# A change to a kernel

A Trainium2 kernel in raw Bass. Each change is traced through the code before it is run; then its result is given, and at the end why.

## The inputs

From the reference program:

~~~python
kernel_name = 'mk_seq_preln_d1_jaxref_r8_865fb7'
~~~

The reference program's inputs, by name, type and shape:

~~~text
L0_attn_hidden_states: float32 [8, 256, 256]
L0_attn_wq: float32 [2048, 256]
L0_attn_wk: float32 [512, 256]
L0_attn_wv: float32 [512, 256]
L0_attn_wo: float32 [256, 2048]
L0_attn_wq_s: float32 [2048, 256]
L0_attn_wk_s: float32 [512, 256]
L0_attn_wv_s: float32 [512, 256]
L0_attn_wo_s: float32 [256, 2048]
L0_ffn_gate_kernel: float32 [256, 8]
L0_ffn_w0_kernel: float32 [8, 256, 512]
L0_ffn_w1_kernel: float32 [8, 256, 512]
L0_ffn_wo_kernel: float32 [8, 512, 256]
~~~

## The kernel

This version passes the check below. Parts that the changes do not touch are left out, as marked.

~~~python
from contextlib import ExitStack
import numpy as np
import concourse.bass as bass
import concourse.mybir as mybir
F32 = mybir.dt.float32
F32R = mybir.dt.float32r
BF16 = mybir.dt.bfloat16
I32 = mybir.dt.int32
U32 = mybir.dt.uint32
ALU = mybir.AluOpType
ACT = mybir.ActivationFunctionType
AX = mybir.AxisListType
P = 128
BATCH, SEQ, EMB = 8, 256, 256
HEADS, KV_HEADS, HD = 32, 8, 64
GROUP = HEADS // KV_HEADS
KT = EMB // P
TT = SEQ // P
TILES = BATCH * TT
TOKENS = BATCH * SEQ
QK = (GROUP + 1) * HD
GW = QK + HD
PAIRS = GROUP // 2
THETA = 500000.0
EPS = 1e-5
MASKED = -1e30
STACK = GROUP * P + 3 * HD
EXPERTS, MLP = 8, 512
MT = MLP // P
BLOCKS = TOKENS * 2 // P + EXPERTS - 1
ROWS = BLOCKS * P
RSQRT_MAGIC = 1597463007.0
SILU = ACT.Silu
def shape_constants():
    inv = (np.float32(1.0) / np.power(np.float32(THETA), np.arange(0, HD, 2, dtype=np.float32) / np.float32(HD))).astype(np.float32)
    ang = np.arange(SEQ, dtype=np.float32)[:, None] * inv[None, :]
    cos, sin = np.cos(ang).astype(np.float32), np.sin(ang).astype(np.float32)
    cos2 = np.concatenate([cos, cos], 1).reshape(TT, P, HD).transpose(1, 0, 2)
    sin2 = np.concatenate([-sin, sin], 1).reshape(TT, P, HD).transpose(1, 0, 2)
    q, k = np.arange(P)[:, None], np.arange(P)[None, :]
    mask = np.concatenate([np.zeros((P, P)), np.where(k > q, MASKED, 0.0)], 1).astype(np.float32)
    ident = np.eye(P, dtype=np.float32)
    before = (q < k).astype(np.float32)
    ones = np.ones((P, P), np.float32)
    attn = np.concatenate([cos2.reshape(P, -1), sin2.reshape(P, -1), mask, ident], 1)
    rev = np.tile(EXPERTS - np.arange(EXPERTS, dtype=np.float32), TILES)
    steps = np.tile(P * np.arange(TILES, dtype=np.float32), EXPERTS)
    starts = np.repeat(P * np.arange(BLOCKS + 1, dtype=np.float32), EXPERTS)
    route = np.concatenate([before, ones, np.tile(np.concatenate([rev, steps, starts]), (P, 1))], 1)
    return np.ascontiguousarray(attn, np.float32), np.ascontiguousarray(route, np.float32)
def attention(nc, ctx, t, x_all, debug=None):
    def sb(name, shape, dt=F32):
        return ctx.enter_context(nc.sbuf_tensor(name, shape, dt))
    def sem(name):
        return ctx.enter_context(nc.semaphore(name))
# ... lines 56 to 59 left out
    ident = tables[:, 2 * TT * HD + 2 * P:2 * TT * HD + 3 * P]
    w_raw = sb("w_raw", [P, 2, KT * GW])
    wo_raw = sb("wo_raw", [P, 2, PAIRS * EMB])
    w_hi = sb("w_hi", [P, KT, KV_HEADS * GW], F32R)
    w_lo = sb("w_lo", [P, KT, KV_HEADS * GW], F32R)
    wo_hi = sb("wo_hi", [P, HEADS // 2 * EMB], F32R)
    wo_lo = sb("wo_lo", [P, HEADS // 2 * EMB], F32R)
# ... lines 67 to 70 left out
    xn = sb("xn", [P, TT, EMB])
# ... lines 72 to 92 left out
    def bank(name):
        return ctx.enter_context(nc.psum_tensor(name, [P, 512], F32))
# ... lines 95 to 102 left out
    w_in = [sem("w_in0"), sem("w_in1")]
    w_split = sem("w_split")
    w_hi_done = sem("w_hi_done")
    wo_in = [sem("wo_in0"), sem("wo_in1")]
    wo_hi_done = sem("wo_hi_done")
    wo_split = sem("wo_split")
    zeroed = sem("zeroed")
    step = sem("step")
    dve_passed = sem("dve_passed")
    pool_passed = sem("pool_passed")
    xn_done = sem("xn_done")
    xT_ps = sem("xT_ps")
# ... lines 115 to 138 left out
    o_lo_done = sem("o_lo_done")
    y_ps = sem("y_ps")
    y_added = sem("y_added")
    WO = PAIRS * EMB
    TURNS = BATCH * KV_HEADS
    def past(n, k):
        return not isinstance(n, int) or n >= k
    def turns(eng, turn):
        def pair(b, i, prepare, last):
            turn(b * KV_HEADS + i * 2, 0, i * 2, b, prepare, False)
            turn(b * KV_HEADS + i * 2 + 1, 1, i * 2 + 1, b, False, last)
        def rounds(b, last_batch):
            with eng.Fori(0, KV_HEADS // 2 - 1) as i:
                pair(b, i, False, False)
            pair(b, KV_HEADS // 2 - 1, not last_batch, last_batch)
# ... lines 154 to 160 left out
    block = ctx.enter_context(nc.Block())
    @block.sync
    def _(sp):
        sp.dma_start(tables[:, :], t["attn_consts"]).then_inc(consts_in, 16)
        x_dram = t["x"].rearrange("b (t p) e -> p (b t) e", p=P)
        sp.dma_start(x_all[:, 0:TT, :], x_dram[:, 0:TT, :]).then_inc(x_first_in, 16)
        for g in range(KV_HEADS):
            if g >= 2:
                sp.wait_ge(w_split, g - 1)
            sp.dma_start(w_raw[:, g % 2, :], t["w_qkv"][:, g, :]).then_inc(w_in[g % 2], 16)
            if g == 1:
                sp.dma_start(x_all[:, TT:TILES, :], x_dram[:, TT:TILES, :]).then_inc(x_rest_in, 16)
            if g >= 2:
                sp.wait_ge(wo_split, g - 1)
            sp.dma_start(wo_raw[:, g % 2, :], t["wo"][:, g * WO:(g + 1) * WO]).then_inc(wo_in[g % 2], 16)
    @block.tensor
    def _(pe):
        def x_transposes(first_tile):
            for tt in range(TT):
                pe.wait_ge(xn_done, first_tile + tt + 1)
                for k in range(KT):
                    mm = nc.tensor.transpose(work[tt][:, k * P:(k + 1) * P], xn[:, tt, k * P:(k + 1) * P], ident)
                mm.then_inc(xT_ps, 1)
        def project(m, parity, g, tt):
            ps = work[(tt + parity) % 2]
# ... lines 186 to 244 left out
        def output(n, g_out):
            pe.wait_ge(o_lo_done, n - 1)
            pe.wait_ge(y_added, n - 1)
            for tt in range(TT):
                i = 0
                for pair in range(PAIRS):
                    for o, w in ((oT_hi, wo_hi), (oT_lo, wo_hi), (oT_hi, wo_lo)):
                        mm = nc.tensor.matmul(y_bank[:, tt * EMB:(tt + 1) * EMB], o[:, pair, tt * P:(tt + 1) * P],
                                              w[:, bass.ds((g_out * PAIRS + pair) * EMB, EMB)],
                                              start=(i == 0), stop=(i == 3 * PAIRS - 1))
                        i += 1
            mm.then_inc(y_ps, 1)
        def turn(n, parity, g, b, prepare, last):
            m, odd = n + 1, 1 - parity
            g_next = (g + 1) % KV_HEADS
            pe.wait_ge(qT_done, n * 2 + 2)
            pe.wait_ge(kT_done, n + 1)
            scores(n, 0)
            if past(n, 1):
                prob_transposes(n - 1, 2)
            if not last:
                if isinstance(b, int) and b == 0 and not (isinstance(g, int) and g == KV_HEADS - 1):
                    pe.wait_ge(w_split, g + 2)
                if isinstance(g, int) and g == KV_HEADS - 1:
                    pe.wait_ge(xT_hi_done, b * TT + 2 * TT)
                    pe.wait_ge(xT_lo_done, b * TT + 2 * TT)
                project(m, odd, g_next, 0)
            scores(n, 1)
            if past(n, 1):
                prob_transposes(n - 1, 3)
            if not last:
                project(m, odd, g_next, 1)
            if past(n, 2):
                if isinstance(b, int) and b == 0:
                    pe.wait_ge(wo_split, g - 1)
                output(n, (g + KV_HEADS - 2) % KV_HEADS)
            scores(n, 2)
            if past(n, 1):
                if isinstance(n, int) and n == 1:
                    pe.wait_ge(zeroed, 1)
                values(n, odd, 0)
            scores(n, 3)
            if not last:
                q_transposes(m, odd, 0)
            prob_transposes(n, 0)
            if not last:
                q_transposes(m, odd, 1)
                k_transposes(m, odd)
            if past(n, 1):
                values(n, odd, 1)
            prob_transposes(n, 1)
            if prepare:
                pe.wait_ge(qT_done, m * 2 + 2)
                pe.wait_ge(kT_done, m + 1)
                x_transposes(b * TT + TT)
            if isinstance(n, int) and n == KV_HEADS - 1:
                pe.wait_ge(wo_split, KV_HEADS)
# ... lines 302 to 319 left out
    def _(act):
# ... lines 321 to 324 left out
        def split_stack(m, tt, first=False):
# ... lines 326 to 330 left out
        def copy_qT(m, parity, tt):
            act.wait_ge(qT_ps, m * 2 + tt + 1)
            nc.scalar.copy(qT[:, tt, :], work[(tt + parity) % 2][:, :]).then_inc(qT_done, 1)
        def copy_kT(m, parity):
            act.wait_ge(kT_ps, m + 1)
            nc.scalar.copy(kT[:, :, :], work[parity][:, :].rearrange("p (f q) -> p f q", f=2)).then_inc(kT_done, 1)
        def exponentials(n, h):
            s = h % 2
            act.wait_ge(s_read, n * GROUP + h + 3)
            act.wait_ge(probs_done, n * GROUP + h + 1)
            nc.scalar.activation(exps[:, s, 0:P], masked[:, s, 0:P], ACT.Exp, bias=neg_max[:, s, 0:1], scale=-1.0,
                                 accum_out=sums[:, s, 0:1])
            nc.scalar.activation(exps[:, s, P:3 * P], masked[:, s, P:3 * P], ACT.Exp, bias=neg_max[:, s, 1:2],
                                 scale=-1.0, accum_out=sums[:, s, 1:2]).then_inc(exp_done, 1)
        def probs_hi(n, h):
            act.wait_ge(pT_ps, n * GROUP + h + 5)
            nc.scalar.copy(pT_hi[:, h, :], p_bank[h % 2][:, 0:3 * P]).then_inc(pT_hi_done, 1)
        def out_hi(n):
            act.wait_ge(o_ps, n)
            nc.scalar.copy(oT_hi[:, :, :], o_bank[:, :].rearrange("p (pair q) -> p pair q", pair=PAIRS)).then_inc(o_hi_done, 1)
        def split_w(p, g):
            act.wait_ge(w_in[p], g * 8 - p * 8 + 16)
            nc.scalar.copy(w_hi[:, :, bass.ds(g * GW, GW)],
                           w_raw[:, p, :].rearrange("p (k n) -> p k n", k=KT)).then_inc(w_hi_done, 1)
        def split_wo(p, g):
            act.wait_ge(wo_in[p], g * 8 - p * 8 + 16)
            nc.scalar.copy(wo_hi[:, bass.ds(g * WO, WO)], wo_raw[:, p, :]).then_inc(wo_hi_done, 1)
        def turn(n, parity, g, b, prepare, last):
            m, odd = n + 1, 1 - parity
            exponentials(n, 0)
            if past(n, 1):
                probs_hi(n - 1, 2)
                probs_hi(n - 1, 3)
            if not last:
                split_stack(m, 0)
            exponentials(n, 1)
            if not last:
                split_stack(m, 1)
            exponentials(n, 2)
            if not last:
                copy_qT(m, odd, 0)
            exponentials(n, 3)
            probs_hi(n, 0)
            if not last:
                copy_qT(m, odd, 1)
                copy_kT(m, odd)
            if isinstance(b, int) and b == 0:
                if not prepare and not (isinstance(g, int) and g >= KV_HEADS - 2):
                    split_w(parity, g + 2)
                split_wo(parity, g)
            if past(n, 1):
                out_hi(n)
            probs_hi(n, 1)
            if prepare:
                x_hi(b * TT + TT, 0)
                x_hi(b * TT + TT + 1, 1)
# ... lines 387 to 401 left out
    def _(dve):
        chain = [0]
        def wait_own(ins):
            chain[0] += 1
            ins.then_inc(step, 1)
            dve.wait_ge(step, chain[0])
        def normalise(tile, tt, first=False):
# ... lines 409 to 418 left out
        def rope(m, parity, tt, first=False):
# ... lines 420 to 441 left out
        def maxima(n, h):
            s = h % 2
            dve.wait_ge(consts_in, 16)
            dve.wait_ge(s_ps, n * GROUP + h + 1)
            dve.wait_ge(exp_done, n * GROUP + h + 1)
            dve.sem_inc(dve_passed, 1)
            nc.vector.tensor_tensor_reduce(masked[:, s, 0:P], s_bank[s][:, 0:P], mask[:, P:2 * P], -(HD ** -0.5), 3e38,
                                           ALU.add, ALU.min, neg_max[:, s, 0:1])
            nc.vector.tensor_tensor_reduce(masked[:, s, P:3 * P], s_bank[s][:, SEQ:2 * SEQ], mask[:, 0:2 * P],
                                           -(HD ** -0.5), 3e38, ALU.add, ALU.min, neg_max[:, s, 1:2]).then_inc(s_read, 1)
# ... lines 452 to 459 left out
        def out_lo(n):
            dve.wait_ge(o_hi_done, n)
            nc.vector.tensor_tensor(oT_lo[:, :, :], o_bank[:, :].rearrange("p (pair q) -> p pair q", pair=PAIRS),
                                    oT_hi[:, :, :].bitcast(F32), ALU.subtract).then_inc(o_lo_done, 1)
        def add_out(n, b):
            dve.wait_ge(y_ps, n - 1)
            dve.wait_ge(y_added, n - 1)
            xs = x_all[:, bass.ds(b * TT, TT), :]
            nc.vector.tensor_tensor(xs, xs, y_bank[:, :].rearrange("p (t e) -> p t e", t=TT), ALU.add).then_inc(y_added, 1)
        def split_w(p, g):
            dve.wait_ge(w_hi_done, g + 1)
            nc.vector.tensor_tensor(w_lo[:, :, bass.ds(g * GW, GW)], w_raw[:, p, :].rearrange("p (k n) -> p k n", k=KT),
                                    w_hi[:, :, bass.ds(g * GW, GW)].bitcast(F32), ALU.subtract).then_inc(w_split, 1)
        def split_wo(p, g):
            dve.wait_ge(wo_hi_done, g + 1)
            nc.vector.tensor_tensor(wo_lo[:, bass.ds(g * WO, WO)], wo_raw[:, p, :],
                                    wo_hi[:, bass.ds(g * WO, WO)].bitcast(F32), ALU.subtract).then_inc(wo_split, 1)
        def turn(n, parity, g, b, prepare, last):
            m, odd = n + 1, 1 - parity
            maxima(n, 0)
            if not last:
                rope(m, odd, 0)
            if past(n, 1):
                probs_lo(n - 1, 2)
            inverses(n, 0)
            maxima(n, 1)
            if not last:
                rope(m, odd, 1)
                stack_low(m, 0)
            if past(n, 1):
                probs_lo(n - 1, 3)
            inverses(n, 1)
            maxima(n, 2)
            if not last:
                stack_low(m, 1)
            maxima(n, 3)
            if past(n, 2):
                add_out(n, b + (g + KV_HEADS - 2) // KV_HEADS - 1)
            inverses(n, 2)
            if prepare:
                normalise(b * TT + TT, 0)
                normalise(b * TT + TT + 1, 1)
            inverses(n, 3)
            probs_lo(n, 0)
            if isinstance(b, int) and b == 0:
                if not prepare and not (isinstance(g, int) and g >= KV_HEADS - 2):
                    split_w(parity, g + 2)
                split_wo(parity, g)
            if past(n, 1):
                out_lo(n)
            probs_lo(n, 1)
            if isinstance(n, int) and n == 0:
                dve.wait_ge(x_rest_in, 16)
                layernorm_stats(TT, TILES)
            if prepare:
                x_lo(b * TT + TT, 0)
                x_lo(b * TT + TT + 1, 1)
# ... lines 517 to 554 left out
    def _(pool):
        def rotate(m, tt, first=False):
            pool.wait_ge(rope_parts, m * 2 + tt + 1)
            if not first:
                pool.wait_ge(stack_hi, m * 2 + tt - 1)
                pool.wait_ge(stack_lo, m * 2 + tt - 1)
            nc.gpsimd.tensor_tensor(rotated[:, tt, :], by_cos[:, tt, :], by_sin[:, tt, :], ALU.add).then_inc(rope_done, 1)
        def divide(n, h):
            s = h % 2
            pool.wait_ge(inv_done, n * GROUP + h + 1)
            pool.wait_ge(pT_ps, n * GROUP + h + 1)
            pool.sem_inc(pool_passed, 1)
            nc.gpsimd.tensor_scalar(probs[:, h, 0:P], exps[:, s, 0:P], inv_sums[:, s, 0:1], 1.0, ALU.mult, ALU.mult)
            nc.gpsimd.tensor_scalar(probs[:, h, P:3 * P], exps[:, s, P:3 * P], inv_sums[:, s, 1:2], 1.0,
                                    ALU.mult, ALU.mult).then_inc(probs_done, 1)
        def split_v(m, parity):
            hi, lo = v_hi[:, parity, :, HD:2 * HD], v_lo[:, parity, :, HD:2 * HD]
            pool.wait_ge(v_read, m * 2 + 2)
            pool.sem_inc(pool_passed, 1)
            nc.gpsimd.tensor_copy(hi, v_raw[:, :, :]).then_inc(v_hi_done, 1)
            pool.wait_ge(v_hi_done, m + 1)
            nc.gpsimd.tensor_tensor(lo, v_raw[:, :, :], hi.bitcast(F32), ALU.subtract).then_inc(v_done, 1)
        def turn(n, parity, g, b, prepare, last):
            m = n + 1
            if past(n, 2):
                pool.wait_ge(o_ps, n - 1)
            split_v(n, parity)
            if not last:
                rotate(m, 0)
            divide(n, 0)
            if not last:
                rotate(m, 1)
            for h in range(1, GROUP):
                divide(n, h)
        pool.sem_inc(probs_done, 2)
        pool.sem_inc(pT_ps, GROUP)
        for z in (v_hi[:, :, :, :], v_lo[:, :, :, :]):
            ins = nc.gpsimd.memset(z.bitcast(F32), 0.0)
        ins.then_inc(zeroed, 1)
        pool.wait_ge(zeroed, 1)
        rotate(0, 0, True)
        rotate(0, 1, True)
        turns(pool, turn)
def route(nc, ctx, t, x_all, r):
    def sb(name, shape, dt=F32):
        return ctx.enter_context(nc.sbuf_tensor(name, shape, dt))
    def sem(name):
        return ctx.enter_context(nc.semaphore(name))
    TE = TILES * EXPERTS
    consts = sb("route_tables", [P, 2 * P + TE + TILES * EXPERTS + (BLOCKS + 1) * EXPERTS])
    before, ones = consts[:, 0:P], consts[:, P:2 * P]
    rev = consts[:, 2 * P:2 * P + TE].rearrange("p (t e) -> p t e", e=EXPERTS)
    steps = consts[:, 2 * P + TE:2 * P + 2 * TE].rearrange("p (e t) -> p e t", e=EXPERTS)
    starts = consts[:, 2 * P + 2 * TE:].rearrange("p (b e) -> p b e", e=EXPERTS)
    ident = sb("route_ident", [P, P])
    gate = sb("gate_in", [P, KT, EXPERTS])
    zeros = sb("zeros", [P, EMB])
    stats = sb("stats2", [P, TILES, 6])
    moments = sb("moments2", [P, TILES, 2])
    rstd = sb("rstd2", [P, TILES])
    newton = sb("newton2", [P, 2, TILES])
    xn = sb("xn2", [P, TILES, EMB])
# ... lines 617 to 631 left out
    row = sb("row", [P, 2, TILES])
    later = sb("later", [P, BLOCKS + 1, EXPERTS])
    owner = sb("owner", [P, BLOCKS + 1])
    tr_bank = [ctx.enter_context(nc.psum_tensor(f"tr{i}", [P, 512], F32)) for i in range(2)]
    logit_bank = ctx.enter_context(nc.psum_tensor("logit_bank", [P, 512], F32))
    rank_bank = ctx.enter_context(nc.psum_tensor("rank_bank", [P, 512], F32))
    consts_in = sem("route_consts_in")
    zero_set = sem("zero_set")
    cleared = sem("cleared")
    step = sem("route_step")
    xn_done = sem("xn2_done")
    xT_ps = sem("xT2_ps")
# ... lines 644 to 646 left out
    ranks_ps = sem("ranks_ps")
    gap_done = sem("gap_done")
    exp_done = sem("gap_exp_done")
    rows_done = sem("rows_done")
    scattered = sem("scattered")
    block = ctx.enter_context(nc.Block())
    @block.sync
    def _(sp):
        sp.dma_start(consts[:, :], t["route_consts"]).then_inc(consts_in, 16)
        sp.dma_start(ident[:, :], t["attn_consts"][:, 2 * TT * HD + 2 * P:]).then_inc(consts_in, 16)
        sp.dma_start(gate[:, :, :], t["gate"].rearrange("p (k e) -> p k e", k=KT)).then_inc(consts_in, 16)
        sp.wait_ge(zero_set, 1)
        src = zeros[:, :].rearrange("p (o e) -> p o e", o=1).to_broadcast([P, BLOCKS, EMB])
        sp.dma_start(t["x_sorted"].rearrange("(b p) e -> p b e", p=P), src).then_inc(cleared, 16)
        sp.wait_ge(cleared, 16)
    @block.gpsimd
    def _(pool):
        nc.gpsimd.memset(zeros[:, :], 0.0).then_inc(zero_set, 1)
        pool.wait_ge(cleared, 16)
        pool.wait_ge(rows_done, 1)
        for tile in range(TILES):
            for c in range(2):
                pool.indirect_dma_start(
                    out=t["x_sorted"], out_offset=bass.IndirectOffsetOnAxis(ap=r["rows"][:, c, tile:tile + 1], axis=0),
                    in_=xn[:, tile, :], in_offset=None).then_inc(scattered, 16)
        pool.wait_ge(scattered, 16 * 2 * TILES)
    @block.tensor
    def _(pe):
        def transposes(i):
            pe.wait_ge(xn_done, i + 1)
            if i >= 2:
                pe.wait_ge(xT_done, i - 1)
            for k in range(KT):
                mm = nc.tensor.transpose(tr_bank[i % 2][:, k * P:(k + 1) * P], xn[:, i, k * P:(k + 1) * P], ident[:, :])
            mm.then_inc(xT_ps, 1)
        def gate_logits(i):
            pe.wait_ge(xT_done, i + 1)
            for k in range(KT):
                mm = nc.tensor.matmul(logit_bank[:, i * EXPERTS:(i + 1) * EXPERTS], xT[:, i % 2, k * P:(k + 1) * P],
                                      gate[:, k, :], start=(k == 0), stop=(k == KT - 1))
            mm.then_inc(logits_ps, 1)
        pe.wait_ge(consts_in, 48)
        for i in range(TILES + 1):
            if i < TILES:
                transposes(i)
            if i >= 1:
                gate_logits(i - 1)
        pe.wait_ge(both_done, 1)
        m = both[:, :, :].rearrange("p t e -> p (t e)")
        nc.tensor.matmul(rank_bank[:, 0:TE], before, m, start=True, stop=True)
        nc.tensor.matmul(rank_bank[:, TE:2 * TE], ones, m, start=True, stop=True).then_inc(ranks_ps, 1)
    @block.scalar
    def _(act):
        for i in range(TILES):
            act.wait_ge(xT_ps, i + 1)
            if i >= 2:
                act.wait_ge(logits_ps, i - 1)
            nc.scalar.copy(xT[:, i % 2, :], tr_bank[i % 2][:, 0:KT * P]).then_inc(xT_done, 1)
        act.wait_ge(gap_done, 1)
        nc.scalar.activation(gap[:, :], gap[:, :], ACT.Exp).then_inc(exp_done, 1)
    @block.vector
    def _(dve):
        chain = [0]
        def wait_own(ins):
            chain[0] += 1
            ins.then_inc(step, 1)
            dve.wait_ge(step, chain[0])
        for i in range(TILES):
            ins = nc.vector.bn_stats(stats[:, i, :], x_all[:, i, :])
# ... lines 716 to 719 left out
        v, y, w = newton[:, 0, :], rstd[:, :], newton[:, 1, :]
        wait_own(nc.vector.tensor_scalar(v, moments[:, :, 1], EPS, None, ALU.add))
        wait_own(nc.vector.tensor_scalar(w.bitcast(I32), v.bitcast(I32), 1, None, ALU.logical_shift_right))
        wait_own(nc.vector.tensor_scalar(y.bitcast(I32), w.bitcast(I32), -1.0, RSQRT_MAGIC, ALU.mult, ALU.add))
# ... lines 724 to 731 left out
        def over_experts(a):
            return a.rearrange("p (t o) -> p t o", o=1).to_broadcast([P, TILES, EXPERTS])
# ... lines 734 to 765 left out
        for e in range(EXPERTS):
            wait_own(nc.vector.tensor_tensor(first_block[:, e + 1:e + 2], first_block[:, e:e + 1], blocks[:, e:e + 1], ALU.add))
        wait_own(nc.vector.tensor_scalar(first_block[:, :], first_block[:, :], float(P), None, ALU.mult))
        earlier = counts[:, 1 - side, :, :]
        wait_own(nc.vector.tensor_tensor(earlier, counts[:, side, :, :], total, ALU.subtract))
        firsts = first_block[:, 0:EXPERTS].rearrange("p (o e) -> p o e", o=1).to_broadcast([P, TILES, EXPERTS])
        wait_own(nc.vector.tensor_tensor(place[:, :, :], earlier, firsts, ALU.add))
        wait_own(nc.vector.tensor_tensor(place[:, :, :], place[:, :, :],
                                         rank_bank[:, 0:TE].rearrange("p (t e) -> p t e", e=EXPERTS), ALU.add))
        for c in range(2):
            wait_own(nc.vector.tensor_tensor(chosen[:, :, :], hot[c][:, :, :], place[:, :, :], ALU.mult))
            wait_own(nc.vector.tensor_reduce(row[:, c, :], chosen[:, :, :], AX.X, ALU.add))
        nc.vector.tensor_copy(r["rows"][:, :, :], row[:, :, :]).then_inc(rows_done, 1)
        bounds = first_block[:, 0:EXPERTS].rearrange("p (o e) -> p o e", o=1).to_broadcast([P, BLOCKS + 1, EXPERTS])
        wait_own(nc.vector.tensor_tensor(later[:, :, :], starts, bounds, ALU.is_ge))
        wait_own(nc.vector.tensor_reduce(owner[:, :], later[:, :, :], AX.X, ALU.add))
        wait_own(nc.vector.tensor_scalar(r["owners"][:, :], owner[:, :], -1.0, None, ALU.add))
def experts(nc, ctx, t, x_all, r):
    def sb(name, shape, dt=F32):
        return ctx.enter_context(nc.sbuf_tensor(name, shape, dt))
    def sem(name):
        return ctx.enter_context(nc.semaphore(name))
    WI, WO = 2 * KT * MLP, MT * EMB
    w_in = sb("w_in_all", [P, EXPERTS * WI])
    w_out = sb("w_out_all", [P, EXPERTS * WO])
    ident = sb("experts_ident", [P, P])
    xs = sb("xs", [P, 2, EMB])
    xT = sb("xsT", [P, 2, KT * P])
# ... lines 794 to 797 left out
    ya = sb("ya", [P, 2, TILES, EMB])
    def bank(name):
        return ctx.enter_context(nc.psum_tensor(name, [P, 512], F32))
    tx, h0, h1, tg, yb = bank("tx"), bank("h0"), bank("h1"), bank("tg"), bank("yb")
    weights_in = sem("weights_in")
    xs_in = [sem("xs_in0"), sem("xs_in1")]
    xT_ps = sem("xsT_ps")
    xT_done = sem("xsT_done")
# ... lines 806 to 811 left out
    yb_ps = sem("yb_ps")
    y_done = sem("y_done")
    y_out = [sem("y_out0"), sem("y_out1")]
    gathered = [sem(f"gathered{i}") for i in range(TILES)]
    weighed = sem("weighed")
    summed = sem("summed")
    stored = sem("stored")
    block = ctx.enter_context(nc.Block())
    x_sorted = t["x_sorted"].rearrange("(b p) e -> b p e", p=P)
    y_sorted = t["y_sorted"].rearrange("(b p) e -> b p e", p=P)
    @block.sync
    def _(sp):
        def load(j, p):
            sp.dma_start(xs[:, p, :], x_sorted[bass.ds(j, 1), :, :].rearrange("o p e -> (o p) e")).then_inc(xs_in[p], 16)
        load(0, 0)
        sp.dma_start(ident[:, :], t["attn_consts"][:, 2 * TT * HD + 2 * P:]).then_inc(weights_in, 16)
        for e in range(EXPERTS):
            sp.dma_start(w_in[:, e * WI:(e + 1) * WI], t["w_in"][:, e * WI:(e + 1) * WI]).then_inc(weights_in, 16)
        sp.dma_start(w_out[:, :], t["w_out"]).then_inc(weights_in, 16)
        load(1, 1)
        with sp.Fori(0, (BLOCKS - 3) // 2) as i:
            sp.wait_ge(xT_ps, i * 2 + 1)
            load(i * 2 + 2, 0)
            sp.wait_ge(xT_ps, i * 2 + 2)
            load(i * 2 + 3, 1)
        sp.wait_ge(xT_ps, BLOCKS - 2)
        load(BLOCKS - 1, 0)
        for i in range(TILES):
            sp.wait_ge(summed, i + 1)
            sp.dma_start(t["out"].rearrange("b (t p) e -> (b t) p e", p=P)[i], x_all[:, i, :]).then_inc(stored, 16)
        sp.wait_ge(stored, 16 * TILES)
    @block.tensor
    def _(pe):
        def x_transposes(j, p, first=False):
            pe.wait_ge(xs_in[p], (j - p) * 8 + 16)
            if not first:
                pe.wait_ge(xT_done, j)
            for k in range(KT):
                mm = nc.tensor.transpose(tx[:, k * P:(k + 1) * P], xs[:, p, k * P:(k + 1) * P], ident[:, :])
            mm.then_inc(xT_ps, 1)
        def hidden(j, p, expert, which):
            ps, done = ((h0, h0_ps), (h1, h1_ps))[which]
            for k in range(KT):
                mm = nc.tensor.matmul(ps[:, :], xT[:, p, k * P:(k + 1) * P],
                                      w_in[:, bass.ds(expert * WI + (which * KT + k) * MLP, MLP)],
                                      start=(k == 0), stop=(k == KT - 1))
            mm.then_inc(done, 1)
        def g_transposes(j):
            pe.wait_ge(gated_done, j + 1)
            for k in range(MT):
                mm = nc.tensor.transpose(tg[:, k * P:(k + 1) * P], gated[:, k * P:(k + 1) * P], ident[:, :])
            mm.then_inc(gT_ps, 1)
        def output(j, expert, first=False):
            pe.wait_ge(gT_done, j + 1)
            if not first:
                pe.wait_ge(y_done, j)
            for k in range(MT):
                mm = nc.tensor.matmul(yb[:, 0:EMB], gT[:, k * P:(k + 1) * P], w_out[:, bass.ds(expert * WO + k * EMB, EMB)],
                                      start=(k == 0), stop=(k == MT - 1))
            mm.then_inc(yb_ps, 1)
        def owner(j):
            return pe.value_load(r["owners"][0:1, bass.ds(j, 1)], min_val=0, max_val=EXPERTS - 1)
        def turn(j, p, last=False):
            expert, last_expert = owner(j), owner(j - 1)
            pe.wait_ge(xT_done, j + 1)
            pe.wait_ge(gated_done, j)
            hidden(j, p, expert, 0)
            g_transposes(j - 1)
            hidden(j, p, expert, 1)
            if not last:
                x_transposes(j + 1, 1 - p)
            output(j - 1, last_expert)
        pe.wait_ge(weights_in, 16 * (EXPERTS + 2))
        x_transposes(0, 0, True)
        expert = owner(0)
        pe.wait_ge(xT_done, 1)
        hidden(0, 0, expert, 0)
        hidden(0, 0, expert, 1)
        x_transposes(1, 1)
        with pe.Fori(0, (BLOCKS - 3) // 2) as i:
            turn(i * 2 + 1, 1)
            turn(i * 2 + 2, 0)
        turn(BLOCKS - 2, 1)
        turn(BLOCKS - 1, 0, last=True)
        g_transposes(BLOCKS - 1)
        output(BLOCKS - 1, owner(BLOCKS - 1))
    @block.scalar
    def _(act):
        def x_copy(j, p):
            act.wait_ge(xT_ps, j + 1)
            nc.scalar.copy(xT[:, p, :], tx[:, 0:KT * P]).then_inc(xT_done, 1)
        def silu(j):
            act.wait_ge(h0_ps, j + 1)
            nc.scalar.activation(act_h[:, :], h0[:, :], SILU).then_inc(silu_done, 1)
        def g_copy(j):
            act.wait_ge(gT_ps, j + 1)
            nc.scalar.copy(gT[:, :], tg[:, :]).then_inc(gT_done, 1)
        def turn(j, p, last=False):
            act.wait_ge(gated_done, j)
            silu(j)
            g_copy(j - 1)
            if not last:
                x_copy(j + 1, 1 - p)
        x_copy(0, 0)
        silu(0)
        x_copy(1, 1)
        with act.Fori(0, (BLOCKS - 3) // 2) as i:
            turn(i * 2 + 1, 1)
            turn(i * 2 + 2, 0)
        turn(BLOCKS - 2, 1)
        turn(BLOCKS - 1, 0, last=True)
        g_copy(BLOCKS - 1)
    @block.vector
    def _(dve):
        def gate_rows(j, first=False):
            dve.wait_ge(silu_done, j + 1)
            dve.wait_ge(h1_ps, j + 1)
            if not first:
                dve.wait_ge(gT_ps, j)
            nc.vector.tensor_tensor(gated[:, :], h1[:, :], act_h[:, :], ALU.mult).then_inc(gated_done, 1)
        def y_copy(j, p, fresh=False):
            dve.wait_ge(yb_ps, j + 1)
            if not fresh:
                dve.wait_ge(y_out[p], (j - p) * 8)
            nc.vector.tensor_copy(y[:, p, :], yb[:, 0:EMB]).then_inc(y_done, 1)
        gate_rows(0, True)
        gate_rows(1)
        y_copy(0, 0, True)
        gate_rows(2)
        y_copy(1, 1, True)
        with dve.Fori(0, (BLOCKS - 3) // 2) as i:
            gate_rows(i * 2 + 3)
            y_copy(i * 2 + 2, 0)
            gate_rows(i * 2 + 4)
            y_copy(i * 2 + 3, 1)
        y_copy(BLOCKS - 1, 0)
        for i in range(TILES):
            xt = x_all[:, i, :]
            dve.wait_ge(gathered[i], 32)
            nc.vector.scalar_tensor_tensor(out=xt, in0=ya[:, 0, i, :], scalar=r["weights"][:, 0, i:i + 1], in1=xt,
                                           op0=ALU.mult, op1=ALU.add).then_inc(weighed, 1)
            dve.wait_ge(weighed, i + 1)
            nc.vector.scalar_tensor_tensor(out=xt, in0=ya[:, 1, i, :], scalar=r["weights"][:, 1, i:i + 1], in1=xt,
                                           op0=ALU.mult, op1=ALU.add).then_inc(summed, 1)
    @block.gpsimd
    def _(pool):
        def store(j, p):
            pool.wait_ge(y_done, j + 1)
            pool.dma_start(y_sorted[bass.ds(j, 1), :, :].rearrange("o p e -> (o p) e"), y[:, p, :]).then_inc(y_out[p], 16)
        store(0, 0)
        with pool.Fori(0, (BLOCKS - 1) // 2) as i:
            store(i * 2 + 1, 1)
            store(i * 2 + 2, 0)
        pool.wait_ge(y_out[0], 16 * ((BLOCKS + 1) // 2))
        pool.wait_ge(y_out[1], 16 * (BLOCKS // 2))
        for i in range(TILES):
            for c in range(2):
                pool.indirect_dma_start(
                    out=ya[:, c, i, :], out_offset=None, in_=t["y_sorted"],
                    in_offset=bass.IndirectOffsetOnAxis(ap=r["rows"][:, c, i:i + 1], axis=0)).then_inc(gathered[i], 16)
def program(nc, t):
    t = dict(t)
    t["x_sorted"] = nc.dram_tensor("x_sorted", [ROWS, EMB], F32).ap()
    t["y_sorted"] = nc.dram_tensor("y_sorted", [ROWS, EMB], F32).ap()
    with ExitStack() as outer:
        x_all = outer.enter_context(nc.sbuf_tensor("x_all", [P, TILES, EMB], F32))
        r = {
            "rows": outer.enter_context(nc.sbuf_tensor("rows", [P, 2, TILES], U32)),
            "weights": outer.enter_context(nc.sbuf_tensor("weights", [P, 2, TILES], F32)),
            "owners": outer.enter_context(nc.sbuf_tensor("owners", [P, BLOCKS + 1], I32)),
        }
        with ExitStack() as ctx:
            attention(nc, ctx, t, x_all)
        with ExitStack() as ctx:
            route(nc, ctx, t, x_all, r)
        with ExitStack() as ctx:
            experts(nc, ctx, t, x_all, r)
def laid_out(x, wq, wk, wv, wo, gate, w0, w1, w2):
    wqT = wq.T.reshape(KT, P, KV_HEADS, GROUP * HD)
    wkT = wk.T.reshape(KT, P, KV_HEADS, HD)
# ... lines 992 to 994 left out
    attn, route = shape_constants()
# ... lines 996 to 1002 left out
def kernel(L0_attn_hidden_states, L0_attn_wq, L0_attn_wk, L0_attn_wv, L0_attn_wo, L0_attn_wq_s, L0_attn_wk_s,
# ... lines 1004 to 1010 left out
    t = {name: nc.dram_tensor(name, a.shape, mybir.dt.from_np(a.dtype), kind="ExternalInput").ap()
         for name, a in arrays.items()}
    t["out"] = nc.dram_tensor("out", (BATCH, SEQ, EMB), F32, kind="ExternalOutput").ap()
# ... lines 1014 to 1016 left out
~~~

## The check

Each version is built for the chip and then run in the instruction-level simulator with its race detector on. The run must end, and the outputs must be finite and agree with the reference within bounds. A version can fail by a data race, a semaphore race, a deadlock, NaN or inf, wrong values, a read of memory that it has not written, or a refusal by the build. The simulator fills memory that was never written with NaN and refuses most reads of bytes that still belong to an earlier tile.

## Change 1, to the kernel above

~~~diff
--- before.py
+++ after.py
@@ -28,9 +28,10 @@
 EXPERTS, MLP = 8, 512
 MT = MLP // P
 BLOCKS = TOKENS * 2 // P + EXPERTS - 1
-ROWS = BLOCKS * P
+PAIRS_ALL = 2 * TOKENS
 RSQRT_MAGIC = 1597463007.0
 SILU = ACT.Silu
+WI, WO = 2 * KT * MLP, MT * EMB
 def shape_constants():
     inv = (np.float32(1.0) / np.power(np.float32(THETA), np.arange(0, HD, 2, dtype=np.float32) / np.float32(HD))).astype(np.float32)
     ang = np.arange(SEQ, dtype=np.float32)[:, None] * inv[None, :]
@@ -46,9 +47,12 @@
     rev = np.tile(EXPERTS - np.arange(EXPERTS, dtype=np.float32), TILES)
     steps = np.tile(P * np.arange(TILES, dtype=np.float32), EXPERTS)
     starts = np.repeat(P * np.arange(BLOCKS + 1, dtype=np.float32), EXPERTS)
-    route = np.concatenate([before, ones, np.tile(np.concatenate([rev, steps, starts]), (P, 1))], 1)
+    lanes = np.arange(P, dtype=np.float32)
+    codes = (P + P * np.arange(2 * TILES, dtype=np.float32))[None, :] + lanes[:, None]
+    route = np.concatenate([before, ones, np.tile(np.concatenate([rev, steps, starts]), (P, 1)),
+                            np.tile(lanes, (P, 1)), codes, lanes[:, None]], 1)
     return np.ascontiguousarray(attn, np.float32), np.ascontiguousarray(route, np.float32)
-def attention(nc, ctx, t, x_all, debug=None):
+def attention(nc, ctx, t, x_all, r=None):
     def sb(name, shape, dt=F32):
         return ctx.enter_context(nc.sbuf_tensor(name, shape, dt))
     def sem(name):
@@ -139,7 +143,7 @@
     o_lo_done = sem("o_lo_done")
     y_ps = sem("y_ps")
     y_added = sem("y_added")
-    WO = PAIRS * EMB
+    GO = PAIRS * EMB
     TURNS = BATCH * KV_HEADS
     def past(n, k):
         return not isinstance(n, int) or n >= k
@@ -172,7 +176,9 @@
                 sp.dma_start(x_all[:, TT:TILES, :], x_dram[:, TT:TILES, :]).then_inc(x_rest_in, 16)
             if g >= 2:
                 sp.wait_ge(wo_split, g - 1)
-            sp.dma_start(wo_raw[:, g % 2, :], t["wo"][:, g * WO:(g + 1) * WO]).then_inc(wo_in[g % 2], 16)
+            sp.dma_start(wo_raw[:, g % 2, :], t["wo"][:, g * GO:(g + 1) * GO]).then_inc(wo_in[g % 2], 16)
+        if r is not None:
+            sp.dma_start(r["w_out"][:, :], t["w_out"]).then_inc(r["weights_in"], 16)
     @block.tensor
     def _(pe):
         def x_transposes(first_tile):
@@ -354,7 +360,7 @@
                            w_raw[:, p, :].rearrange("p (k n) -> p k n", k=KT)).then_inc(w_hi_done, 1)
         def split_wo(p, g):
             act.wait_ge(wo_in[p], g * 8 - p * 8 + 16)
-            nc.scalar.copy(wo_hi[:, bass.ds(g * WO, WO)], wo_raw[:, p, :]).then_inc(wo_hi_done, 1)
+            nc.scalar.copy(wo_hi[:, bass.ds(g * GO, GO)], wo_raw[:, p, :]).then_inc(wo_hi_done, 1)
         def turn(n, parity, g, b, prepare, last):
             m, odd = n + 1, 1 - parity
             exponentials(n, 0)
@@ -472,8 +478,8 @@
                                     w_hi[:, :, bass.ds(g * GW, GW)].bitcast(F32), ALU.subtract).then_inc(w_split, 1)
         def split_wo(p, g):
             dve.wait_ge(wo_hi_done, g + 1)
-            nc.vector.tensor_tensor(wo_lo[:, bass.ds(g * WO, WO)], wo_raw[:, p, :],
-                                    wo_hi[:, bass.ds(g * WO, WO)].bitcast(F32), ALU.subtract).then_inc(wo_split, 1)
+            nc.vector.tensor_tensor(wo_lo[:, bass.ds(g * GO, GO)], wo_raw[:, p, :],
+                                    wo_hi[:, bass.ds(g * GO, GO)].bitcast(F32), ALU.subtract).then_inc(wo_split, 1)
         def turn(n, parity, g, b, prepare, last):
             m, odd = n + 1, 1 - parity
             maxima(n, 0)
@@ -601,14 +607,15 @@
     def sem(name):
         return ctx.enter_context(nc.semaphore(name))
     TE = TILES * EXPERTS
-    consts = sb("route_tables", [P, 2 * P + TE + TILES * EXPERTS + (BLOCKS + 1) * EXPERTS])
+    at = 2 * P + 2 * TE + (BLOCKS + 1) * EXPERTS
+    consts = sb("route_tables", [P, at + P + 2 * TILES + 1])
     before, ones = consts[:, 0:P], consts[:, P:2 * P]
     rev = consts[:, 2 * P:2 * P + TE].rearrange("p (t e) -> p t e", e=EXPERTS)
     steps = consts[:, 2 * P + TE:2 * P + 2 * TE].rearrange("p (e t) -> p e t", e=EXPERTS)
-    starts = consts[:, 2 * P + 2 * TE:].rearrange("p (b e) -> p b e", e=EXPERTS)
+    starts = consts[:, 2 * P + 2 * TE:at].rearrange("p (b e) -> p b e", e=EXPERTS)
+    lanes, codes, lane = consts[:, at:at + P], consts[:, at + P:at + P + 2 * TILES], consts[:, at + P + 2 * TILES:]
     ident = sb("route_ident", [P, P])
     gate = sb("gate_in", [P, KT, EXPERTS])
-    zeros = sb("zeros", [P, EMB])
     stats = sb("stats2", [P, TILES, 6])
     moments = sb("moments2", [P, TILES, 2])
     rstd = sb("rstd2", [P, TILES])
@@ -632,12 +639,18 @@
     row = sb("row", [P, 2, TILES])
     later = sb("later", [P, BLOCKS + 1, EXPERTS])
     owner = sb("owner", [P, BLOCKS + 1])
+    rows = sb("rows", [P, 2 * TILES], I32)
+    row_part = sb("row_part", [P, 2, 2 * TILES], I32)
+    row_block = sb("row_block", [P, 2 * TILES])
+    row_lane = sb("row_lane", [P, 2 * TILES])
+    lane_hot = sb("lane_hot", [P, 2 * TILES, P])
+    block_hot = sb("block_hot", [P, 2 * TILES, BLOCKS])
+    pair_of = sb("pair_of", [P, 2, BLOCKS])
     tr_bank = [ctx.enter_context(nc.psum_tensor(f"tr{i}", [P, 512], F32)) for i in range(2)]
     logit_bank = ctx.enter_context(nc.psum_tensor("logit_bank", [P, 512], F32))
     rank_bank = ctx.enter_context(nc.psum_tensor("rank_bank", [P, 512], F32))
+    pair_bank = ctx.enter_context(nc.psum_tensor("pair_bank", [P, 512], F32))
     consts_in = sem("route_consts_in")
-    zero_set = sem("zero_set")
-    cleared = sem("cleared")
     step = sem("route_step")
     xn_done = sem("xn2_done")
     xT_ps = sem("xT2_ps")
@@ -647,29 +660,18 @@
     ranks_ps = sem("ranks_ps")
     gap_done = sem("gap_done")
     exp_done = sem("gap_exp_done")
-    rows_done = sem("rows_done")
-    scattered = sem("scattered")
+    block_hot_done = sem("block_hot_done")
+    lane_hot_done = sem("lane_hot_done")
+    pairs_ps = sem("pairs_ps")
+    xn_out = sem("xn_out")
     block = ctx.enter_context(nc.Block())
     @block.sync
     def _(sp):
         sp.dma_start(consts[:, :], t["route_consts"]).then_inc(consts_in, 16)
         sp.dma_start(ident[:, :], t["attn_consts"][:, 2 * TT * HD + 2 * P:]).then_inc(consts_in, 16)
         sp.dma_start(gate[:, :, :], t["gate"].rearrange("p (k e) -> p k e", k=KT)).then_inc(consts_in, 16)
-        sp.wait_ge(zero_set, 1)
-        src = zeros[:, :].rearrange("p (o e) -> p o e", o=1).to_broadcast([P, BLOCKS, EMB])
-        sp.dma_start(t["x_sorted"].rearrange("(b p) e -> p b e", p=P), src).then_inc(cleared, 16)
-        sp.wait_ge(cleared, 16)
-    @block.gpsimd
-    def _(pool):
-        nc.gpsimd.memset(zeros[:, :], 0.0).then_inc(zero_set, 1)
-        pool.wait_ge(cleared, 16)
-        pool.wait_ge(rows_done, 1)
-        for tile in range(TILES):
-            for c in range(2):
-                pool.indirect_dma_start(
-                    out=t["x_sorted"], out_offset=bass.IndirectOffsetOnAxis(ap=r["rows"][:, c, tile:tile + 1], axis=0),
-                    in_=xn[:, tile, :], in_offset=None).then_inc(scattered, 16)
-        pool.wait_ge(scattered, 16 * 2 * TILES)
+        for e in range(EXPERTS):
+            sp.dma_start(r["w_in"][:, e * WI:(e + 1) * WI], t["w_in"][:, e * WI:(e + 1) * WI]).then_inc(r["weights_in"], 16)
     @block.tensor
     def _(pe):
         def transposes(i):
@@ -695,6 +697,12 @@
         m = both[:, :, :].rearrange("p t e -> p (t e)")
         nc.tensor.matmul(rank_bank[:, 0:TE], before, m, start=True, stop=True)
         nc.tensor.matmul(rank_bank[:, TE:2 * TE], ones, m, start=True, stop=True).then_inc(ranks_ps, 1)
+        pe.wait_ge(block_hot_done, 1)
+        for i in range(2 * TILES):
+            pe.wait_ge(lane_hot_done, i // (TILES // 2) + 1)
+            mm = nc.tensor.matmul(pair_bank[:, 0:BLOCKS], lane_hot[:, i, :], block_hot[:, i, :],
+                                  start=(i == 0), stop=(i == 2 * TILES - 1))
+        mm.then_inc(pairs_ps, 1)
     @block.scalar
     def _(act):
         for i in range(TILES):
@@ -702,8 +710,13 @@
             if i >= 2:
                 act.wait_ge(logits_ps, i - 1)
             nc.scalar.copy(xT[:, i % 2, :], tr_bank[i % 2][:, 0:KT * P]).then_inc(xT_done, 1)
+            if i % 4 == 3:
+                act.wait_ge(xn_done, i + 1)
+                nc.scalar.dma_start(t["xn"].rearrange("(t p) e -> p t e", p=P)[:, i - 3:i + 1, :],
+                                    xn[:, i - 3:i + 1, :]).then_inc(xn_out, 16)
         act.wait_ge(gap_done, 1)
         nc.scalar.activation(gap[:, :], gap[:, :], ACT.Exp).then_inc(exp_done, 1)
+        act.wait_ge(xn_out, 16 * TILES // 4)
     @block.vector
     def _(dve):
         chain = [0]
@@ -775,19 +788,39 @@
         for c in range(2):
             wait_own(nc.vector.tensor_tensor(chosen[:, :, :], hot[c][:, :, :], place[:, :, :], ALU.mult))
             wait_own(nc.vector.tensor_reduce(row[:, c, :], chosen[:, :, :], AX.X, ALU.add))
-        nc.vector.tensor_copy(r["rows"][:, :, :], row[:, :, :]).then_inc(rows_done, 1)
+        wait_own(nc.vector.tensor_copy(rows[:, :], row[:, :, :].rearrange("p c t -> p (c t)")))
+        nc.vector.tensor_scalar(row_part[:, 0, :], rows[:, :], 7, None, ALU.logical_shift_right)
+        wait_own(nc.vector.tensor_scalar(row_part[:, 1, :], rows[:, :], P - 1, None, ALU.bitwise_and))
+        nc.vector.tensor_copy(row_block[:, :], row_part[:, 0, :])
+        wait_own(nc.vector.tensor_copy(row_lane[:, :], row_part[:, 1, :]))
+        def spread(a, n):
+            return a.rearrange("p (t o) -> p t o", o=1).to_broadcast([P, a.shape[1], n])
+        blocks_line = starts[:, 0:BLOCKS, 0].rearrange("p (o b) -> p o b", o=1).to_broadcast([P, 2 * TILES, BLOCKS])
+        wait_own(nc.vector.tensor_scalar(row_block[:, :], row_block[:, :], float(P), None, ALU.mult))
+        wait_own(nc.vector.tensor_tensor(block_hot[:, :, :], blocks_line, spread(row_block[:, :], BLOCKS), ALU.is_equal))
+        nc.vector.tensor_tensor(block_hot[:, :, :], block_hot[:, :, :], spread(codes, BLOCKS), ALU.mult).then_inc(block_hot_done, 1)
+        lanes_line = lanes.rearrange("p (o q) -> p o q", o=1).to_broadcast([P, TILES // 2, P])
+        for i in range(0, 2 * TILES, TILES // 2):
+            nc.vector.tensor_tensor(lane_hot[:, i:i + TILES // 2, :], lanes_line, spread(row_lane[:, i:i + TILES // 2], P),
+                                    ALU.is_equal).then_inc(lane_hot_done, 1)
         bounds = first_block[:, 0:EXPERTS].rearrange("p (o e) -> p o e", o=1).to_broadcast([P, BLOCKS + 1, EXPERTS])
         wait_own(nc.vector.tensor_tensor(later[:, :, :], starts, bounds, ALU.is_ge))
         wait_own(nc.vector.tensor_reduce(owner[:, :], later[:, :, :], AX.X, ALU.add))
-        wait_own(nc.vector.tensor_scalar(r["owners"][:, :], owner[:, :], -1.0, None, ALU.add))
+        nc.vector.tensor_scalar(r["owners"][:, :], owner[:, :], -1.0, None, ALU.add)
+        dve.wait_ge(pairs_ps, 1)
+        wait_own(nc.vector.tensor_scalar(pair_of[:, 0, :], pair_bank[:, 0:BLOCKS], lane, None, ALU.max))
+        nc.vector.tensor_copy(r["to_pair"][:, :], pair_of[:, 0, :])
+        wait_own(nc.vector.tensor_scalar(pair_of[:, 1, :], pair_of[:, 0, :], float(TOKENS - P), None, ALU.add))
+        wait_own(nc.vector.tensor_copy(r["from_token"][:, :], pair_of[:, 1, :]))
+        wait_own(nc.vector.tensor_scalar(r["from_token"][:, :], r["from_token"][:, :], TOKENS - 1, None, ALU.bitwise_and))
 def experts(nc, ctx, t, x_all, r):
     def sb(name, shape, dt=F32):
         return ctx.enter_context(nc.sbuf_tensor(name, shape, dt))
     def sem(name):
         return ctx.enter_context(nc.semaphore(name))
-    WI, WO = 2 * KT * MLP, MT * EMB
-    w_in = sb("w_in_all", [P, EXPERTS * WI])
-    w_out = sb("w_out_all", [P, EXPERTS * WO])
+    w_in, w_out, weights_in = r["w_in"], r["w_out"], r["weights_in"]
+    from_now = sb("from_now", [P, 2], U32)
+    to_now = sb("to_now", [P, 2], U32)
     ident = sb("experts_ident", [P, P])
     xs = sb("xs", [P, 2, EMB])
     xT = sb("xsT", [P, 2, KT * P])
@@ -799,7 +832,7 @@
     def bank(name):
         return ctx.enter_context(nc.psum_tensor(name, [P, 512], F32))
     tx, h0, h1, tg, yb = bank("tx"), bank("h0"), bank("h1"), bank("tg"), bank("yb")
-    weights_in = sem("weights_in")
+    ident_in = sem("experts_ident_in")
     xs_in = [sem("xs_in0"), sem("xs_in1")]
     xT_ps = sem("xsT_ps")
     xT_done = sem("xsT_done")
@@ -812,30 +845,25 @@
     yb_ps = sem("yb_ps")
     y_done = sem("y_done")
     y_out = [sem("y_out0"), sem("y_out1")]
-    gathered = [sem(f"gathered{i}") for i in range(TILES)]
+    pool_passed = sem("experts_pool_passed")
+    from_ready = sem("from_ready")
+    to_ready = sem("to_ready")
+    QUARTERS = 4
+    pairs_in = [sem(f"pairs_in{i}") for i in range(QUARTERS)]
     weighed = sem("weighed")
     summed = sem("summed")
     stored = sem("stored")
     block = ctx.enter_context(nc.Block())
-    x_sorted = t["x_sorted"].rearrange("(b p) e -> b p e", p=P)
-    y_sorted = t["y_sorted"].rearrange("(b p) e -> b p e", p=P)
     @block.sync
     def _(sp):
-        def load(j, p):
-            sp.dma_start(xs[:, p, :], x_sorted[bass.ds(j, 1), :, :].rearrange("o p e -> (o p) e")).then_inc(xs_in[p], 16)
-        load(0, 0)
-        sp.dma_start(ident[:, :], t["attn_consts"][:, 2 * TT * HD + 2 * P:]).then_inc(weights_in, 16)
-        for e in range(EXPERTS):
-            sp.dma_start(w_in[:, e * WI:(e + 1) * WI], t["w_in"][:, e * WI:(e + 1) * WI]).then_inc(weights_in, 16)
-        sp.dma_start(w_out[:, :], t["w_out"]).then_inc(weights_in, 16)
-        load(1, 1)
-        with sp.Fori(0, (BLOCKS - 3) // 2) as i:
-            sp.wait_ge(xT_ps, i * 2 + 1)
-            load(i * 2 + 2, 0)
-            sp.wait_ge(xT_ps, i * 2 + 2)
-            load(i * 2 + 3, 1)
-        sp.wait_ge(xT_ps, BLOCKS - 2)
-        load(BLOCKS - 1, 0)
+        sp.dma_start(ident[:, :], t["attn_consts"][:, 2 * TT * HD + 2 * P:]).then_inc(ident_in, 16)
+        sp.wait_ge(y_out[0], 16 * ((BLOCKS + 1) // 2))
+        sp.wait_ge(y_out[1], 16 * (BLOCKS // 2))
+        pairs = t["y_pairs"][P:, :].rearrange("(c t p) e -> p c t e", c=2, p=P)
+        step = TILES // QUARTERS
+        for i in range(QUARTERS):
+            for c in range(2):
+                sp.dma_start(ya[:, c, i * step:(i + 1) * step, :], pairs[:, c, i * step:(i + 1) * step, :]).then_inc(pairs_in[i], 16)
         for i in range(TILES):
             sp.wait_ge(summed, i + 1)
             sp.dma_start(t["out"].rearrange("b (t p) e -> (b t) p e", p=P)[i], x_all[:, i, :]).then_inc(stored, 16)
@@ -881,8 +909,9 @@
             if not last:
                 x_transposes(j + 1, 1 - p)
             output(j - 1, last_expert)
-        pe.wait_ge(weights_in, 16 * (EXPERTS + 2))
+        pe.wait_ge(ident_in, 16)
         x_transposes(0, 0, True)
+        pe.wait_ge(weights_in, 16 * (EXPERTS + 1))
         expert = owner(0)
         pe.wait_ge(xT_done, 1)
         hidden(0, 0, expert, 0)
@@ -947,7 +976,7 @@
         y_copy(BLOCKS - 1, 0)
         for i in range(TILES):
             xt = x_all[:, i, :]
-            dve.wait_ge(gathered[i], 32)
+            dve.wait_ge(pairs_in[i * QUARTERS // TILES], 32)
             nc.vector.scalar_tensor_tensor(out=xt, in0=ya[:, 0, i, :], scalar=r["weights"][:, 0, i:i + 1], in1=xt,
                                            op0=ALU.mult, op1=ALU.add).then_inc(weighed, 1)
             dve.wait_ge(weighed, i + 1)
@@ -955,33 +984,53 @@
                                            op0=ALU.mult, op1=ALU.add).then_inc(summed, 1)
     @block.gpsimd
     def _(pool):
-        def store(j, p):
+        def gather(j, p, first=False):
+            if not first:
+                pool.wait_ge(xT_ps, j - 1)
+                pool.sem_inc(pool_passed, 1)
+            nc.gpsimd.tensor_copy(from_now[:, p:p + 1], r["from_token"][:, bass.ds(j, 1)]).then_inc(from_ready, 1)
+            pool.wait_ge(from_ready, j + 1)
+            pool.indirect_dma_start(
+                out=xs[:, p, :], out_offset=None, in_=t["xn"],
+                in_offset=bass.IndirectOffsetOnAxis(ap=from_now[:, p:p + 1], axis=0)).then_inc(xs_in[p], 16)
+        def scatter(j, p, first=False):
             pool.wait_ge(y_done, j + 1)
-            pool.dma_start(y_sorted[bass.ds(j, 1), :, :].rearrange("o p e -> (o p) e"), y[:, p, :]).then_inc(y_out[p], 16)
-        store(0, 0)
-        with pool.Fori(0, (BLOCKS - 1) // 2) as i:
-            store(i * 2 + 1, 1)
-            store(i * 2 + 2, 0)
-        pool.wait_ge(y_out[0], 16 * ((BLOCKS + 1) // 2))
-        pool.wait_ge(y_out[1], 16 * (BLOCKS // 2))
-        for i in range(TILES):
-            for c in range(2):
-                pool.indirect_dma_start(
-                    out=ya[:, c, i, :], out_offset=None, in_=t["y_sorted"],
-                    in_offset=bass.IndirectOffsetOnAxis(ap=r["rows"][:, c, i:i + 1], axis=0)).then_inc(gathered[i], 16)
+            if not first:
+                pool.wait_ge(y_out[1 - p], (j + p) * 8)
+            pool.sem_inc(pool_passed, 1)
+            nc.gpsimd.tensor_copy(to_now[:, p:p + 1], r["to_pair"][:, bass.ds(j, 1)]).then_inc(to_ready, 1)
+            pool.wait_ge(to_ready, j + 1)
+            pool.indirect_dma_start(
+                out=t["y_pairs"], out_offset=bass.IndirectOffsetOnAxis(ap=to_now[:, p:p + 1], axis=0),
+                in_=y[:, p, :], in_offset=None).then_inc(y_out[p], 16)
+        gather(0, 0, True)
+        gather(1, 1, True)
+        gather(2, 0)
+        scatter(0, 0, True)
+        with pool.Fori(0, (BLOCKS - 3) // 2) as i:
+            gather(i * 2 + 3, 1)
+            scatter(i * 2 + 1, 1)
+            gather(i * 2 + 4, 0)
+            scatter(i * 2 + 2, 0)
+        scatter(BLOCKS - 2, 1)
+        scatter(BLOCKS - 1, 0)
 def program(nc, t):
     t = dict(t)
-    t["x_sorted"] = nc.dram_tensor("x_sorted", [ROWS, EMB], F32).ap()
-    t["y_sorted"] = nc.dram_tensor("y_sorted", [ROWS, EMB], F32).ap()
+    t["xn"] = nc.dram_tensor("xn_rows", [TOKENS, EMB], F32).ap()
+    t["y_pairs"] = nc.dram_tensor("y_pairs", [P + PAIRS_ALL, EMB], F32).ap()
     with ExitStack() as outer:
         x_all = outer.enter_context(nc.sbuf_tensor("x_all", [P, TILES, EMB], F32))
         r = {
-            "rows": outer.enter_context(nc.sbuf_tensor("rows", [P, 2, TILES], U32)),
+            "to_pair": outer.enter_context(nc.sbuf_tensor("to_pair", [P, BLOCKS], U32)),
+            "from_token": outer.enter_context(nc.sbuf_tensor("from_token", [P, BLOCKS], U32)),
             "weights": outer.enter_context(nc.sbuf_tensor("weights", [P, 2, TILES], F32)),
             "owners": outer.enter_context(nc.sbuf_tensor("owners", [P, BLOCKS + 1], I32)),
+            "w_out": outer.enter_context(nc.sbuf_tensor("w_out_all", [P, EXPERTS * WO], F32)),
+            "weights_in": outer.enter_context(nc.semaphore("weights_in")),
         }
         with ExitStack() as ctx:
-            attention(nc, ctx, t, x_all)
+            attention(nc, ctx, t, x_all, r)
+        r["w_in"] = outer.enter_context(nc.sbuf_tensor("w_in_all", [P, EXPERTS * WI], F32))
         with ExitStack() as ctx:
             route(nc, ctx, t, x_all, r)
         with ExitStack() as ctx:
~~~

### Trace

1. Hunks in order.
- Constants: `ROWS` goes; `PAIRS_ALL` = 4096, module `WI` = 2048, `WO` = 1024.
- `shape_constants`: `route` gains `lanes` (128 columns), `codes` (32), `lane` (1).
- `attention`: takes `r`; local `WO` becomes `GO` = 512 in four hunks; SP also loads `r["w_out"]`, +16 on `weights_in`.
- `route` buffers: `consts` widened; `zeros` out; `rows`, `row_part` (I32), `row_block`, `row_lane`, `lane_hot`, `block_hot`, `pair_of`, PSUM `pair_bank` in; four new semaphores.
- `route` SP and Pool: clear and scatter removed; eight `w_in` loads on `weights_in`.
- `route` PE: 32 matmuls into `pair_bank`.
- `route` ACT: four DMAs `xn` to `t["xn"]`, on `xn_out`.
- `route` DVE: one-hots, `to_pair`, `from_token`.
- `experts`: weights from `r`; `from_now`, `to_now`; `ident_in`, `pairs_in`; SP loads `ya` from `y_pairs`; PE and DVE waits moved; Pool `gather` and `scatter`.
- `program`: DRAM `xn_rows` [2048, 256], `y_pairs` [4224, 256]; `to_pair`, `from_token` U32; `w_out`, `w_in`, `weights_in` in the outer scope.

2. Space. In `attention` the printed tensors are `w_hi`+`w_lo` 48 KiB, `wo_hi`+`wo_lo` 32, raw 10, `x_all` 16, and now `w_out` 32: 138 KiB. Lines 56 to 92 hold further buffers that are left out, so the total cannot be formed; `w_in` (64 KiB) is allocated only after `attention` closes. In `route`: 16 + 32 + 64 outer, `xn` 16, `lane_hot` 16, `block_hot` about 5, tables about 4: about 153 KiB printed, five PSUM banks printed. `experts` holds the same weights as before.

3. `consts` width: at = 256 + 256 + 40·8 = 832; 832 + 128 + 32 + 1 = 993, equal to the host concatenation 128 + 128 + 576 + 128 + 32 + 1.

4. `weights_in`: 16 from `attention`, 128 from `route`, total 144; PE waits `16 * (EXPERTS + 1)` = 144, the full count, before the first `hidden`. No engine waits for these DMAs inside the block that issues them. Can an in-flight write hit reused memory? `w_out` and `w_in` belong to `outer` and stay allocated, so no inner tensor shares their bytes. What the builder does with an outstanding DMA at a block's end the Trainium skill does not say. `ident_in` at 16 covers `x_transposes(0, 0, True)`.

5. Waits on removed semaphores: `zero_set`, `cleared`, `rows_done`, `scattered`, `gathered`. All guarded `x_sorted`, `y_sorted`, `r["rows"]` or the gathers into `ya`. The new DRAM hand-over is `t["xn"]`: for i = 3, 7, 11, 15 ACT waits `xn_done >= i + 1` and stores tiles i−3..i; `act.wait_ge(xn_out, 16 * TILES // 4)` = 64 is all four. All 2048 rows are written before `route` ends.

6. DVE neighbours without a wait. The shift into `row_part[:, 0]` has no increment; the next op, the `bitwise_and` into `row_part[:, 1]`, is under `wait_own`; then `tensor_copy(row_block, row_part[:, 0])` reads. The Trainium skill, "VectorE: DVE Perf Modes", warns that back-to-back read-after-write on DVE is unsafe and that a semaphore or one intervening op removes it; both are present. The same shape holds for `row_block` (copy, waited copy of `row_lane`, multiply), for `r["owners"]` and `r["to_pair"]`, each followed by later `wait_own` ops before the block ends. `block_hot` is written under `wait_own`, then multiplied in place. `spread(codes, ...)` and `lane` need `consts_in`; the DVE wait on it is in the left-out lines 734 to 765 or earlier, and DVE's read of `rank_bank` follows PE's `consts_in >= 48` through `ranks_ps`.

7. PE: `block_hot_done >= 1`, then `lane_hot_done >= i // 8 + 1`: i = 0 needs 1, i = 8 needs 2, i = 31 needs 4; DVE increments at i = 0, 8, 16, 24, four times. Operands [128,128] and [128,39] fp32 from SBUF, one group, own bank; DVE reads it only after `pairs_ps >= 1`, one PSUM input with an SBUF pointer scalar.

8. Values. out[q, b] sums code·[lane = q]·[block = b]; rows are unique, so each cell holds one code 128 + 128·i + p or 0. With i = c·16 + t, `pairs = y_pairs[P:]` as "(c t p)" puts that pair at row code. Empty cells become `max(0, lane)` = q, a dump row below 128. `from_token` = (code + 1920) & 2047 = (128·t + p) for both c, e.g. c=1, t=0, p=5: 2181 + 1920 = 4101, & 2047 = 5. Empty cell q gives 1920 + q, a written row. The largest code is 4223, in bounds. Should the fp32 matmul round a code, the write to U32 could land one off; codes are below 2^13 times 1.0, so exact products are expected. Shift and `and` keep I32 to I32 and U32 to U32, as bit operations need.

9. `gather`. Order of j: 0, 1, 2, then 3..38 over 18 trips (last trip i = 17: 37, 38). `from_ready >= j + 1` counts its own copy. Is `xs[:, p]` or `from_now[:, p]` overwritten early? `xT_ps >= j - 1` means the transposes of block j−2 finished, and those waited `xs_in[p] >= (j-2-p)*8 + 16`, the completion of gather j−2, which read the index. PE values: j=0 16, j=1 16, j=2 32, j=38 320 after 20 gathers on slot 0. One DMA per semaphore is in flight.

10. `scatter`. Dump rows 0..127 are written by several blocks: ordered? `y_out[1 - p] >= (j + p) * 8`: j=1 waits `y_out[0] >= 16` (scatter 0); j=2 waits `y_out[1] >= 16` (scatter 1); j=3 waits `y_out[0] >= 32`; j=38 waits `y_out[1] >= 304`, 19 odd scatters. Every scatter follows the completion of the one before, which also frees `to_now[:, p]`. Indices within one DMA are distinct, as the Trainium skill, "DMA: Bandwidth & Descriptors", requires. DVE `y_copy(2, 0)` waits `y_out[0] >= 16` before rewriting `y[:, 0]`. The wait at 16 on `y_out[0]` precedes scatter 2's issue by way of `y_done >= 3`.

11. Deadlock? Pool: g0, g1, g2 (needs `xT_ps` 1), s0 (needs `y_done` 1). PE's `output(0)` sits in turn(1) after `x_transposes(2)`, which needs g2, already issued. g3 needs `xT_ps` 2, from the prologue; s1 needs `output(1)` in turn(2) after `x_transposes(3)`, needing g3, issued before. Last trip: g38, then s36 needs turn(37), which transposes block 38. `y_copy(j)` needs scatter j−2, earlier in Pool's order. No cycle forms.

12. Tail: SP waits `y_out[0] >= 320`, `y_out[1] >= 304`, the full counts; all 4096 codes were scattered, so rows 128..4223 are written. `pairs_in[i // 4] >= 32` is both DMAs of that quarter.

13. No fault follows from the printed lines. Open risks: SBUF in `attention` with 32 KiB more, and DMAs outstanding across blocks. The riskiest new access is the repeated write of the dump rows of `y_pairs`, closed by `pool.wait_ge(y_out[1 - p], (j + p) * 8)`. The forecast is a pass.

Verdict before the run: it passes the check (chance of passing: 62 in 100).

### Result

The version passed the check.

## Why change 1 passed

A near version failed with a data race:

~~~text
RaceCondition: Single-core race (core 0)
WRITE(y_pairs) without proper synchronization with prior op WRITE(y_pairs) that updates y_out0 to 304, but this WRITE only waited on y_out0 >= 288. Both are SDMA packets (numbered per (queue, engine) ring, over the whole run, in the order their producers registered them): prior is packet #75 on SWDGE queue 0 (qPoolDynamic) engine 0; current is packet #76 on SWDGE queue 0 (qPoolDynamic) engine 0: same ring (engine 0), but no packet from #75 up to (not including) #76 carries DMB or WB, and a bit on the later packet itself orders nothing before it. Remedy: DMB or WB on the earlier packet (or one  [cut]
[cut]
~~~

From that version to this one:

~~~diff
--- before.py
+++ after.py
@@ -994,6 +994,8 @@
                 out=xs[:, p, :], out_offset=None, in_=t["xn"],
                 in_offset=bass.IndirectOffsetOnAxis(ap=from_now[:, p:p + 1], axis=0)).then_inc(xs_in[p], 16)
-        def scatter(j, p):
+        def scatter(j, p, first=False):
             pool.wait_ge(y_done, j + 1)
+            if not first:
+                pool.wait_ge(y_out[1 - p], (j + p) * 8)
             pool.sem_inc(pool_passed, 1)
             nc.gpsimd.tensor_copy(to_now[:, p:p + 1], r["to_pair"][:, bass.ds(j, 1)]).then_inc(to_ready, 1)
@@ -1004,12 +1006,13 @@
         gather(0, 0, True)
         gather(1, 1, True)
+        gather(2, 0)
+        scatter(0, 0, True)
         with pool.Fori(0, (BLOCKS - 3) // 2) as i:
-            gather(i * 2 + 2, 0)
-            scatter(i * 2, 0)
             gather(i * 2 + 3, 1)
             scatter(i * 2 + 1, 1)
-        gather(BLOCKS - 1, 0)
-        for j in range(BLOCKS - 3, BLOCKS):
-            scatter(j, j % 2)
+            gather(i * 2 + 4, 0)
+            scatter(i * 2 + 2, 0)
+        scatter(BLOCKS - 2, 1)
+        scatter(BLOCKS - 1, 0)
 def program(nc, t):
     t = dict(t)
~~~

The riskiest place is `y_pairs`. An empty cell of `to_pair` becomes `max(0, lane)`, so every block with padding scatters into the same rows 0 to 127. The message states the rule: two DMA writes to the same bytes are not ordered by sharing a ring. The Trainium skill, "DMA: Bandwidth & Descriptors", agrees that sharing a queue or engine is not a substitute for waiting on the earlier DMA's completion semaphore.

The near version ended with `for j in range(BLOCKS - 3, BLOCKS): scatter(j, j % 2)`, each call waiting on `y_done` and its own `to_ready`, not on `y_out`. The write that brings `y_out0` to 304 is the 19th even scatter, j = 36. The later write is the next packet on that ring (#76 after #75), and the next Pool DMA in the code is j = 37. On `y_out0`, its `y_done >= 38` carries only the wait of `y_copy(36, 0)`, `y_out[0] >= 288`, the message's number. That DVE wait protects `y[:, p]`: `y_copy(j, p)` waits for scatter j − 2, so 288 covers scatter 34, not scatter 36.

The passing version adds `pool.wait_ge(y_out[1 - p], (j + p) * 8)`. For `scatter(37, 1)` this is `y_out[0] >= 304`, the missing count; for j = 38 it is `y_out[1] >= 304`. The second hunk peels `scatter(0, 0, True)` out of the loop, since it has no predecessor.

Only `y_pairs[P:, :]` is read back, so the near version's overlap likely leaves the output intact on a chip (not run).

The trace in hindsight. The forecast was right. Step 10 decided it: it named the shared dump rows and the wait on `y_out[1 - p]`, and its counts recount correctly. Step 2 is false in "138 KiB": it omits the printed `xn` [P, TT, EMB], 2 KiB, so the printed sum is about 140. Its "about 153 KiB" for `route` likewise omits about 4 KiB of small printed tensors (`later`, `ident`, `stats` and others), so that sum is about 157. Step 5 is false for `zero_set`: that wait guarded `zeros`, between the memset and the DMA that read it, and `zeros` is removed as well. Step 4's "no inner tensor shares their bytes" is false for `w_in` against `attention`'s buffers, since `w_in` is allocated after `attention` frees its buffers. Steps 2 and 6 rested on left-out lines (buffers, the DVE `consts_in` wait). The pass settles that `w_out` fits in `attention` and that the build and simulator accept DMAs outstanding across blocks; the chip was not run.

To carry over. When an indirect scatter sends padding lanes to shared dump rows, check that each scatter waits for the completion count of the one just before it. A wait inherited from a double buffer reaches only two scatters back.
